# A change to a kernel

A Trainium2 kernel in raw Bass for eight cores. Each change is traced through the code before it is run; then its result is given, and at the end why.

## The inputs

From the reference program:

~~~python
kernel_name = 'mk_prb_d2_jaxref_r8_6cacd9'
~~~

The reference program's inputs, by name, type and shape, before any split over the cores:

~~~text
L0_attn_x: float32 [4, 1024, 128]
L0_attn_lambdas: float32 [6, 1, 1, 128]
L0_attn_k_A: float32 [128, 64]
L0_attn_k_B: float32 [64, 128]
L0_attn_g_A: float32 [128, 128]
L0_attn_g_B: float32 [128, 128]
L0_attn_w_A: float32 [128, 64]
L0_attn_w_B: float32 [64, 128]
L0_attn_w_miu: float32 [1, 1, 128]
L0_attn_a_A: float32 [128, 64]
L0_attn_a_B: float32 [64, 128]
L0_attn_a_time: float32 [1, 1, 128]
L0_attn_x_A: float32 [128, 192]
L0_attn_x_B: float32 [6, 32, 128]
L0_attn_x_miu: float32 [1, 1, 128]
L0_attn_x_time: float32 [2, 64]
L0_attn_gn_gamma: float32 [128]
L0_attn_gn_beta: float32 [128]
L0_attn_rW: float32 [128, 128]
L0_attn_kW: float32 [128, 128]
L0_attn_vW: float32 [128, 128]
L0_attn_oW: float32 [128, 128]
L0_ffn_Wr: float32 [128, 8]
L0_ffn_W1: float32 [8, 128, 192]
L0_ffn_W2: float32 [8, 192, 128]
L0_ffn_W3: float32 [8, 128, 192]
L1_attn_Wq: float32 [128, 128]
L1_attn_Wk: float32 [128, 128]
L1_attn_Wv: float32 [128, 128]
L1_attn_Wo: float32 [128, 128]
L1_ffn_shared_w1: float32 [512, 128]
L1_ffn_shared_w2: float32 [128, 512]
L1_ffn_experts_w1: float32 [8, 512, 128]
L1_ffn_experts_w2: float32 [8, 128, 512]
L1_ffn_gate_w: float32 [8, 128]
~~~

## The kernel

This version passes the check below. Parts that the changes do not touch are left out, as marked.

~~~python
from contextlib import ExitStack
import numpy as np
import concourse.bass as bass
from concourse import mybir
ALU = mybir.AluOpType
ACT = mybir.ActivationFunctionType
AX = mybir.AxisListType
F32 = mybir.dt.float32
F32R = mybir.dt.float32r
BF16 = mybir.dt.bfloat16
I32 = mybir.dt.int32
U32 = mybir.dt.uint32
NCORES = 8
P = 128
NC = 8
NB = NC // 2
TOK = NB * P
FIRST = NB - 1
NFULL = NC - FIRST
FTOK = NFULL * P
LN_EPS = 1e-5
NG = 6
MIXK = 32
LORA = 64
NH = 2
HS = P // NH
NU = NH * NC
GN_EPS = 1e-5 * NH
LEVELS = [1, 2, 4, 8, 16, 32, 64]
HALF = P // 2
MASKED_LEVELS = 5
NE = 8
HID0 = 192
K0 = NE * HID0 // P
PAIR_TILES = 2 * HID0 // P
H1 = 16
D1 = P // H1
WIN = 64
QUAD = 4
VW = D1 + 1
HPG = 32 // D1
NDUOS = NB * H1 // (2 * QUAD)
DUOS = H1 // (2 * QUAD)
MASKED = -1.0e30
NF = NE + 1
K1 = 4
PACKS = {
# ... lines 48 to 54 left out
MIX_A, MIX_B = "wkva", "rg"
WARM = [8, 4]
XD_ON_DVE = [(0, "w"), (0, "v")]
G_NO = {g: n for n, g in enumerate("rwkvag")}
ENDS = [(0, 3), (3, NFULL)]
PARTS = [(0, 3), (3, NFULL)]
PAST_GROUPS = {f"p{h}": [(c, h) for c in range(FIRST)] for h in range(NH)}
FULL_GROUPS = {**{f"c{FIRST}{h}": [(FIRST, h)] for h in range(NH)},
               **{f"c{c}{h}": [(c, h), (c + 1, h)] for h in range(NH) for c in range(NB, NC, 2)}}
GROUPS = {**PAST_GROUPS, **FULL_GROUPS}
TILE_GROUPS = [[g for g in GROUPS if GROUPS[g][0][0] < NB], [g for g in GROUPS if GROUPS[g][0][0] >= NB]]
HEAD_PAIRS = [[tuple(g for g in GROUPS if GROUPS[g][0][0] == c) for c in (0, FIRST)], [tuple(g for g in GROUPS if GROUPS[g][0][0] == c) for c in range(NB, NC, 2)]]
UNIT = {pair: u for u, pair in enumerate(pair for g in GROUPS.values() for pair in g)}
def turned(T):
    return [(u, 1 if u < len(PAST_GROUPS) * FIRST else 3) for u in range(8 * T, 8 * T + 8)]
def units(group):
    first = UNIT[GROUPS[group][0]]
    return slice(first, first + len(GROUPS[group]))
SPLIT_FROM = 3
AHEAD = 2
def split_no(kind, k):
    return 2 * (k - SPLIT_FROM) + (kind == "gate")
KEPT_PARTS = [(0, 0), (0, 1), (1, 0)]
PAUSE = {"grow": 24}
def cost(step):
    kind, arg = step[0], step[1:]
    if kind == "lev":
        return len(GROUPS[arg[1][0]]) * (2 if arg[0] > 1 and arg[1][0] in PAST_GROUPS else 4)
    if kind == "inv":
        return 9
    if kind in ("hid", "gate") and arg[0] >= SPLIT_FROM:
        return 6
    if kind in ("out", "out3"):
        return 14
    if kind in ("miu", "low", "proj", "hid", "gate", "hid3", "gate3", "tok", "turn", "normb"):
        return 16 if kind == "tok" or arg[-1] == "k" and kind == "proj" else 8
    if kind in tuple("XUSY"):
        return {"X": 5, "U": 3, "S": 3, "Y": 7}[kind]
    return 0
def weave(*lists):
    spread = []
    for i, steps in enumerate(lists):
        spans = [PAUSE[s[0]] if s[0] in PAUSE else cost(s) for s in steps]
        at = 0
        for n, s in enumerate(steps):
            at = sum(spans[:n]) + spans[n] / 2 if s[0] not in PAUSE else at
            spread.append((at / sum(spans), i, s))
    return [s for _, _, s in sorted(spread, key=lambda x: x[:2])]
def schedule():
    fill = []
    for j in range(NE // 2):
        for k in range(PAIR_TILES * j, PAIR_TILES * (j + 1)):
            fill += [("hid", k), ("gate", k)]
        fill += [("out", j, half) for half in range(2) if j < NE // 2 - 1]
    fill += [(kind, j) for j in range(K0 // 4) for kind in ("hid3", "gate3")]
    fill += [("out3", half) for half in range(2)]
    fill += [("out", NE // 2 - 1, 0)]
    later = [("out", j, 1) for j in (NE // 2 - 2, NE // 2 - 1)]
    fill = [step for step in fill if step not in later]
    for product in [step for step in fill if step[0] in ("hid", "gate") and step[1] >= SPLIT_FROM]:
        for ahead, part in ((AHEAD + 1, "w_hi"), (AHEAD, "w_lo")):
            at = fill.index(product)
            while ahead:
                at -= 1
                ahead -= fill[at][0] not in ("w_hi", "w_lo")
            fill.insert(at, (part, *product))
    def filler(n):
        taken = []
        while n:
            taken.append(fill.pop(0))
            n -= taken[-1][0] not in ("w_hi", "w_lo")
        return taken
    def inverse(T):
        return [("inv", T, n, k) for n in LEVELS[1:] for k in "VD"]
    def levels(T):
        s = []
        for L in LEVELS:
            if L == LEVELS[0]:
                s += [("lev", 0, pair) for pair in HEAD_PAIRS[T] if pair[0] in FULL_GROUPS]
            s += [("lev", L, pair) for pair in HEAD_PAIRS[T]] + [("grow", L, T)]
        return s
    s = [("stats", 0), ("xnT", 0), ("stats", 1), ("mixin", 0), ("mix", 0), ("xnT", 1), ("miu", 0, "k"), ("mixin", 1),
         ("miu", 0, "w"), ("miu", 0, "a"), ("low", 0, "k"), ("mix", 1), ("miu3", "r"), *filler(1), ("miu", 0, "v"),
         ("low", 0, "w"), *filler(2), ("low", 0, "a"), *filler(2), ("logit0",), ("route0",),
         ("proj", 0, "k"), ("proj", 0, "w"), ("proj", 0, "a"), *filler(1), ("proj", 0, "r"), ("norm", 0), *filler(1),
         ("miu3", "g"), ("miu", 1, "k"), *filler(1), ("normb", 0), ("x_parts",), ("low", 0, "g"), ("miu", 1, "w"),
         ("proj", 0, "v"), *filler(1), ("proj", 0, "g"), ("miu", 1, "a"), *filler(1), ("miu", 1, "r"), *filler(1),
         ("miu", 1, "v"), *filler(1), ("miu", 1, "g")]
    own = [("low", 1, g) for g in "kwag"] + [("proj", 1, "k"), *filler(1), ("proj", 1, "w"), ("proj", 1, "a"), *filler(1), ("norm", 1),
           ("proj", 1, "r"), ("proj", 1, "v"), ("proj", 1, "g")]
    s += weave(levels(0), own + filler(2) + [("normb", 1)])
    s += [("inv0", 0), *filler(2), ("turn", 0), ("tok", 0), *filler(1)]
    s += weave(levels(1), inverse(0), filler(6))
    s += [("inv0", 1), *filler(2), ("turn", 1), ("tok", 1), ("bonus",), *filler(2)]
    s += weave(inverse(1), [(k, c) for c in range(NB) for k in "XUS"], filler(7))
    s += [("Y", FIRST)]
    n = len(fill)
    s += [("X", NB), *filler(n // 4), ("U", NB), *filler(n // 4), ("S", NB), ("Y", NB),
          ("X", NB + 1), *filler(len(fill) // 2), ("U", NB + 1), *filler(len(fill)), ("S", NB + 1), ("Y", NB + 1), ("gn", 0),
          ("X", NB + 2), ("gn_root", 0), later[0], ("U", NB + 2), ("gn_scale", 0), ("S", NB + 2), ("Y", NB + 2),
          ("X", NB + 3), ("f1", 0, 0), ("f1", 0, 1), ("zT", 0), later[1], ("U", NB + 3), ("o", 0), ("ln1", 0), ("ln1_root", 0),
          ("Y", NB + 3), ("ln1_norm", 0), ("gn", 1), ("x1T", 0), ("gn_root", 1), ("gn_scale", 1), ("qk", 0)]
    assert not fill
    att = [("sc", 0)]
    for n in range(NDUOS):
        att += [("pt", n), ("sc", n + 1), ("av", n)] if n < NDUOS - 1 else [("pt", n), ("av", n)]
    own_att = [att[:3 * NDUOS // 2], att[3 * NDUOS // 2:]]
    ends = {0: [("v", 0)], 1: [("zT", 1)], 2: [("logit1", 0), ("o", 1)], 3: [("ln1", 1)], 4: [("route1", 0)], 5: [("ln1_norm", 1)],
            7: [("x1T", 1)], 8: [("qk", 1)], 10: [("v", 1)], 12: [("logit1", 1)], 13: [("route1", 1)]}
    last = [("ctx", 1), ("cT", 1), ("o1", 1)]
    pairs = NF * K1 // 2
    sums = []
    for p in range(2):
        for j in range(pairs + (1 - p)):
            if j < pairs:
                s.append(("h1", p, j))
            if j < pairs and j % 2:
                e = turn1("y1", p, j // 2) + 2
                if e < 2 * NF:
                    s.append(("f1", e // NF, e % NF))
            if j:
                s.append(("hid1", p, j - 1))
            if p and j >= pairs - 4:
                s, sums = s + sums, []
            if j % 2 and j > 1:
                s.append(("y1", p, j // 2 - 1))
                sums.append(("sum1", p, j // 2 - 1))
            if p == 0 and j % 2 == 0:
                s += ends.get(j, [])
            if (p, j) == (0, 5):
                s.append(("ln1_root", 1))
            if own_att[0] or p and own_att[1]:
                s.append(own_att[0 if own_att[0] else 1].pop(0))
            elif p and last and (last[0][0] != "o1" or j % 2 == 0):
                s.append(last.pop(0))
            if (p, j) == (0, pairs):
                s.append(("ctx", 0))
            if (p, j) == (1, 0):
                s += [("y1", 0, NF - 1), ("cT", 0)]
                sums.append(("sum1", 0, NF - 1))
            if not p or j < pairs - 4:
                s, sums = s + sums, []
            if (p, j) == (1, 1):
                s.append(("o1", 0))
            if p == 0 and j % 2:
                s += ends.get(j, [])
    s += [("hid1", 1, pairs - 1), *sums, ("y1", 1, NF - 1), ("sum1", 1, NF - 1)]
    assert not any(own_att) and not last
    return s
def own_chunks(p):
    lo, hi = PARTS[p]
    return max(lo - 1, 0), hi - 1
def turn1(kind, p, n):
    return p * (NF if kind == "y1" else NF * K1 // 2) + n
def banks_of(step):
    kind, arg = step[0], step[1:]
    if kind in ("xnT", "norm", "normb"):
        return [f"{kind}{arg[0]}"]
    if kind == "mix":
        return [f"mixA{arg[0]}", f"mixB{arg[0]}"]
    if kind in ("logit0", "bonus"):
        return [kind]
    if kind == "miu3":
        return [f"miu3{arg[0]}"]
    if kind in ("miu", "low"):
        return [f"{kind}{arg[0]}{arg[1]}"]
    if kind == "proj":
        return [f"{arg[1]}{arg[0]}"]
    if kind == "lev":
        return [f"lev{arg[0]}_{g}" for g in arg[1]]
    if kind == "inv":
        T, n, k = arg
        return [f"inv{T}_{n}{way}" for way in ("VT" if (n, k) == (HALF, "V") else k)]
    if kind == "turn":
        return [f"turn{arg[0]}{q}" for q in range(2)]
    if kind == "tok":
        return [f"ktok{arg[0]}", f"btok{arg[0]}"]
    if kind in tuple("XUSY"):
        return [f"{kind}{arg[0]}"]
    if kind in ("hid", "gate", "hid3", "gate3"):
        return [f"{kind[0]}{3 if kind[-1] == '3' else 0}_{arg[0]}"]
    if kind == "out":
        return [f"y0_{2 * arg[0] + odd}_{arg[1]}" for odd in range(2)]
    if kind == "out3":
        return [f"y3_{odd}_{arg[0]}" for odd in range(2)]
    if kind in ("zT", "o", "x1T", "logit1", "cT", "o1"):
        return [f"{kind}_{arg[0]}"]
    if kind == "qk":
        return [f"{g}_{arg[0]}" for g in ("q1", "k1")]
    if kind == "v":
        return [f"{g}_{arg[0]}" for g in ("v1", "v1p")]
    if kind in ("sc", "pt"):
        return [f"{kind}{arg[0]}_{i}" for i in range(2)]
    if kind == "av":
        return [f"av{p}" for p in range(2) if arg[0] == DUOS * own_chunks(p)[0]]
    if kind in ("h1", "y1"):
        return [f"{kind}_{turn1(*step)}"]
    return []
SECOND_BANKS = {"v1_0": 2, "v1p_0": 3, "zT_1": 4, "logit1_0": 0, "o_1": 7, "x1T_1": 7, "q1_1": 7, "k1_1": 1, "v1_1": 7, "v1p_1": 1, "logit1_1": 1,
                "cT_0": 1, "o1_0": 0, "cT_1": 0, "o1_1": 1}
def psum_plan(steps):
    plan, turn, second = [], 0, False
    for step in steps:
        second = second or step[0] == "h1"
        for name in banks_of(step):
            if name.startswith("sc"):
                bank = int(name[-1])
            elif name.startswith("pt"):
                bank = 2 + int(name[-1])
            elif name.startswith("av"):
                bank = 4
            elif name.startswith("h1_"):
                bank = 5 + int(name[3:]) % 2
            elif name.startswith("y1_"):
                bank = 7
            elif second:
                bank = SECOND_BANKS[name]
            else:
                bank = turn % 8
                turn += 1
            plan.append((name, bank))
    return plan
def build(nc, io, out):
    steps = schedule()
    plan = psum_plan(steps)
    bank_of, turn_of, turns, fill_of, fills_of = {}, {}, [0] * 8, {}, [0] * 8
    for name, b in plan:
        bank_of[name], turn_of[name], fill_of[name] = b, turns[b], fills_of[b]
        turns[b] += 1
        fills_of[b] += not name.startswith("av")
    with ExitStack() as ctx:
        def sb(name, shape, dt=F32):
            return ctx.enter_context(nc.sbuf_tensor(name, shape, dt))
        def sem(name):
            return ctx.enter_context(nc.semaphore(name))
        banks = [ctx.enter_context(nc.psum_tensor(f"bank{b}", [P, 512], F32)) for b in range(8)]
        bank_filled = [sem(f"bank_filled{b}") for b in range(8)]
        bank_taken = [sem(f"bank_taken{b}") for b in range(8)]
        def bank(name):
            return banks[bank_of[name]]
        def wait_free(eng, name):
            if turn_of[name]:
                eng.wait_ge(bank_taken[bank_of[name]], turn_of[name])
        def is_filled(name):
            return bank_filled[bank_of[name]], fill_of[name] + 1
        def is_taken(name):
            return bank_taken[bank_of[name]], turn_of[name] + 1
        def fills(name):
            return bank_filled[bank_of[name]], 1
        def takes(name):
            return bank_taken[bank_of[name]], 1
        def region(name, cols):
            whole, used = sb(name, [P, cols]), [0]
            def cut(*shape, rows=P):
                n = int(np.prod(shape))
                v = whole[0:rows, used[0]:used[0] + n]
                used[0] += n
                assert used[0] <= cols, (name, used[0], cols)
                if len(shape) == 2:
                    v = v.rearrange("p (a b) -> p a b", a=shape[0])
                if len(shape) == 3:
                    v = v.rearrange("p (a b c) -> p a b c", a=shape[0], b=shape[1])
                return v
            return cut
        pack, W = {}, {}
        for name, columns in PACKS.items():
            pack[name] = sb(f"pack_{name}", [P, sum(n for _, _, n in columns)])
            at = 0
            for key, rows_, n in columns:
                W[key] = pack[name][0:rows_, at:at + n]
                at += n
        F1_parts = sb("F1_parts", [P, 2, 2, K1 * P], F32R)
        x1_parts = sb("x1_parts", [P, 2, TOK], F32R)
        W_parts = F1_parts[:].rearrange("p e h c -> p (e h c)").rearrange("p (i h c) -> p i h c", h=2, c=P)
        x0_parts = x1_parts
        experts0 = region("experts0", 2 * NE * HID0 + K0 * P)
        W1, W3, W2 = experts0(NE * HID0), experts0(NE * HID0), experts0(K0, P)
        assert 2 * NE * HID0 + K0 * P == NF * K1 * P
        F2 = W1.tensor[:, 0:NF * K1 * P].rearrange("p (k d) -> p k d", d=P)
        ident = sb("ident", [P, P])
# ... lines 335 to 376 left out
        comb = [sb("comb0", [P, NFULL, NE])]
        neg_max = sb("neg_max", [P, 2, 2, QUAD])
        cut = region("xd_inv", 4 * NC * P)
        xd = cut(4, NC * P)
# ... lines 381 to 390 left out
        def chain_view(*shape):
            nonlocal at
            n = int(np.prod(shape))
            v = mix_tensor[:, at:at + n].rearrange("p (a b) -> p a b", a=shape[0])
            at += n
            assert at <= sum(sizes)
            return v
        k_tok, b_tok = chain_view(NC, P), chain_view(NC, P)
        inv = chain_view(NU // 2, HALF)
        X, U = chain_view(NU, HS), chain_view(NU, HS)
# ... lines 401 to 406 left out
        def F1_of(n0, n1):
            n, whole = K1 * P, mix_tensor if n0 < F1_first else xd_tensor
            first = 0 if n0 < F1_first else F1_first
            return whole[:, (n0 - first) * n:(n1 - first) * n]
# ... lines 411 to 418 left out
        A = cut(NU, 4, P)
        A_tensor, at1 = A.tensor, 0
        def layer1_view(*shape):
            nonlocal at1
            n = int(np.prod(shape))
            v = A_tensor[:, at1:at1 + n]
            at1 += n
            assert at1 <= NU * 4 * P
            if len(shape) == 2:
                v = v.rearrange("p (a b) -> p a b", a=shape[0])
            if len(shape) == 3:
                v = v.rearrange("p (a b c) -> p a b c", a=shape[0], b=shape[1])
            return v
# ... lines 432 to 434 left out
        v1, v1p = layer1_view(NB, H1, VW), layer1_view(NB, H1, VW)
        prob = bk[:].rearrange("p a (i c) -> p a i c", i=2)
        pT = ra[:].rearrange("p a (i c) -> p a i c", i=2)
        ctx1 = layer1_view(NB, P)
        cT = layer1_view(TOK)
        acc1 = layer1_view(NB, P)
        prob_inv = layer1_view(NB, H1)
        comb.append(layer1_view(NB, NE))
        xn = act0[:, 0, :].rearrange("p (b d) -> p b d", b=NB)
        x_in = [sem("x_past_in"), sem("x_own_in")]
# ... lines 445 to 450 left out
        def made(name, k):
            assert k >= 1
            if name not in counts:
                counts[name] = sem(name)
            return counts[name], k
        def makes(name):
            if name not in counts:
                counts[name] = sem(name)
            counted[name] = counted.get(name, 0) + 1
            return counts[name], 1
        def settle(eng):
            eng.sem_inc(settled, 1)
        def cols(b, n=P):
            return slice(b * n, (b + 1) * n)
        def rows(h):
            return slice(h * HS, (h + 1) * HS)
        def tile_cols(T):
            return slice(T * TOK, (T + 1) * TOK)
        def full_cols(T):
            return slice(0, P) if T == 0 else slice(P, FTOK)
        def full_as_window(T):
            return slice(FIRST * P, NB * P) if T == 0 else slice(TOK, 2 * TOK)
        def halves_decay(L, T):
            d = (decay[:] if L == 1 else block_decay[L][:])[:, T * TOK // L:(T + 1) * TOK // L]
            return d.rearrange("p (g h) -> p g h", h=2)
        def halves(t, L):
            return t.rearrange("p (g h t) -> p g h t", h=2, t=L)
        def first(t, L):
            return t.rearrange("p s (g h t) -> p s g h t", h=2, t=L)[:, :, :, 0, :]
        def second(t, L):
            return t.rearrange("p s (g h t) -> p s g h t", h=2, t=L)[:, :, :, 1, :]
        act_half, act_used_by, before = {}, {}, [None, None]
# ... lines 483 to 488 left out
        def key_cols(p):
            b0, b1 = own_chunks(p)
            return (WIN + b0 * P if p else 0), WIN + b1 * P
        def gn_apply(eng, p):
            lo, hi = ENDS[p]
            us, n = slice(2 * lo, 2 * hi), 2 * (hi - lo)
            eng.tensor_tensor(y[:, us], y[:, us], gn_mom[:, us, 0:1].broadcast_to([P, n, HS]), ALU.subtract).then_inc(*makes("y_step"))
        def gn_scale(eng, p):
            lo, hi = ENDS[p]
            us, n = slice(2 * lo, 2 * hi), 2 * (hi - lo)
            eng.wait_ge(*made("gn_scale", p + 1))
            eng.wait_ge(*made("y_step", 3 * p + 1))
            eng.tensor_tensor(y[:, us], y[:, us], gn_rstd[:, us].unsqueeze(2).broadcast_to([P, n, HS]), ALU.mult).then_inc(*makes("y_step"))
            eng.wait_ge(*made("y_step", 3 * p + 2))
            ym = y[:, us].rearrange("p (b h) d -> p b (h d)", h=NH)
            eng.wait_ge(*made("z_add_step", 4))
            eng.tensor_tensor(ym, ym, g_tok[:, lo:hi, :], ALU.mult).then_inc(*makes("y_step"))
            eng.wait_ge(*made("y_step", 3 * p + 3))
            eng.tensor_tensor(ym, ym, z_add[:, lo:hi, :], ALU.add).then_inc(*makes("z_ready"))
        def own_half(h):
            return rows(h), cols(h, HALF)
        W_SLOTS = W_parts.shape[1]
# ... lines 511 to 513 left out
        def _(sp):
# ... lines 515 to 528 left out
            out_chunks = out.rearrange("(c t) d -> t c d", t=P)
            for p, last in ((0, "o1_0"), (1, f"y1_{turn1('y1', 1, NF - 1)}")):
                b = slice(*own_chunks(p))
                sp.wait_ge(*is_taken(last))
# ... lines 533 to 535 left out
        def _(pool):
            n = 0
            def link(ins):
                nonlocal n
                n += 1
                ins.then_inc(const_step, 1)
                pool.wait_ge(const_step, n)
# ... lines 543 to 557 left out
            for m, L in enumerate(LEVELS):
                G = P // (2 * L)
# ... lines 560 to 564 left out
            def second_half_masks():
                for h in range(2):
                    r, at = own_half(h)
                    link(pool.tensor_copy(own_mask[r], level_mask[r, 0:len(LEVELS) - 1, cols(h, HALF // 2)]))
                    link(pool.tensor_copy(own_ident[r], ident[r, at]))
                for m, L in enumerate(LEVELS[:MASKED_LEVELS]):
                    G, v = P // (2 * L), late_mask[:, m, :].rearrange("p (g t) -> p g t", t=L)
                    link(pool.memset(v, 1.0))
                    link(pool.affine_select(out=v, in_=v, compare_op=ALU.is_ge, fill=0.0, base=-L,
                                            pattern=[[-2 * L, G], [0, L]], channel_multiplier=1))
                    link(pool.affine_select(out=v, in_=v, compare_op=ALU.is_ge, fill=0.0, base=2 * L - 1,
                                            pattern=[[2 * L, G], [0, L]], channel_multiplier=-1))
# ... lines 577 to 598 left out
            def step(kind, *arg):
# ... lines 600 to 612 left out
                if kind == "normb":
                    T = arg[0]
# ... lines 615 to 622 left out
                if kind == "grow":
                    L, T = arg
# ... lines 625 to 629 left out
                    G, F = TOK // (2 * L), P // (2 * L)
# ... lines 631 to 660 left out
                if kind == "f1":
# ... lines 662 to 669 left out
                    pool.tensor_tensor(lo, F1_of(n, n + 1), hi, ALU.subtract).then_inc(*makes("F1_split"))
                if kind == "qk" and arg[0] == 0:
                    pool.wait_ge(*is_filled("q1_0"))
                    for v in (v1, v1p):
                        pool.memset(v.rearrange("p b h d -> p (b h) d")[:, :, D1:VW], 1.0).then_inc(*makes("ones_ready"))
                if kind == "inv0":
                    T = arg[0]
# ... lines 677 to 690 left out
        def _(act):
            act.wait_ge(front_consts, 1)
            def bring(function):
                act.activation(table_bait[:], ident[:, 0:1], function)
            bring(ACT.Sqrt)
            def copy(dst, src, name):
                act.wait_ge(*is_filled(name))
                act.activation(dst, src, ACT.Copy).then_inc(*takes(name))
# ... lines 699 to 711 left out
            def step(kind, *arg):
# ... lines 713 to 722 left out
                if kind == "stats":
                    T = arg[0]
                    act.wait_ge(*made("norm_var0", T + 1))
                    act.activation(rstd[:, NB * T:NB * T + NB], rstd[:, NB * T:NB * T + NB], ACT.Sqrt).then_inc(*makes("norm_root0"))
                if kind == "xnT":
                    T = arg[0]
                    copy(xnT[:, 1 + T * TOK:1 + (T + 1) * TOK], bank(f"xnT{T}")[:], f"xnT{T}")
                if kind == "mix":
                    T = arg[0]
# ... lines 732 to 735 left out
                    act.activation(mixB[:, n], bank(f"mixB{T}")[0:2 * MIXK, 0:n.stop - n.start], ACT.Tanh).then_inc(*takes(f"mixB{T}"))
                if kind in ("route0", "route1"):
                    L, p, (b0, b1) = kind[-1], *((arg[0], own_chunks(arg[0])) if arg else (0, (0, NFULL)))
                    act.wait_ge(*made("gap_ready" + L, p + 1))
                    act.activation(top_exp[:, b0:b1], top_gap[:, b0:b1], ACT.Exp).then_inc(*makes("top_exp" + L))
                if kind == "low":
                    T, g = arg
# ... lines 743 to 746 left out
                if kind == "proj":
# ... lines 748 to 752 left out
                    if g == "w":
                        act.activation(decay[:, at], bank(name)[:], ACT.Sigmoid, bias=W["w_miu"]).then_inc(*takes(name))
                    if g == "k":
                        act.activation(k_raw[:, at], bank(name)[:], ACT.Copy)
                        act.activation(k_sq[:, at], bank(name)[:], ACT.Square).then_inc(*takes(name))
                    if g == "a":
                        act.activation(bk[:, 1, at], bank(name)[:], ACT.Sigmoid, bias=W["a_time"]).then_inc(*takes(name))
                    if g == "v":
                        act.activation(v_tok[:, NB * T:NB * T + NB, :].rearrange("p b d -> p (b d)"), bank(name)[:], ACT.Copy).then_inc(*takes(name))
# ... lines 762 to 765 left out
                if kind == "norm":
                    T = arg[0]
# ... lines 768 to 771 left out
                if kind == "normb":
                    T = arg[0]
# ... lines 774 to 778 left out
                if kind == "inv" and arg[2] == "V":
                    T, n, _ = arg
                    us, r = slice(8 * T, 8 * T + 8), slice(0, HALF if n == HALF else P)
                    copy(V[r, us, :].rearrange("p u t -> p (u t)"), bank(f"inv{T}_{n}V")[r, :], f"inv{T}_{n}V")
                    if n == HALF:
                        act.wait_ge(*is_taken(f"inv{T}_{n // 2}D"))
                        act.wait_ge(*made(f"inv_whole{T}", 1))
                        for h in range(2):
                            r, at = own_half(h)
                            act.activation(invT[r, us, at], own[r, us, :], ACT.Copy).then_inc(*makes(f"inv_whole{T}"))
                if kind == "turn":
                    T = arg[0]
                    act.wait_ge(*made("inv_base", 2 * (T + 1)))
                    for q in range(2):
                        name = f"turn{T}{q}"
                        act.wait_ge(*is_filled(name))
                        for i, (u, which) in enumerate(turned(T)[4 * q:4 * q + 4]):
                            ins = act.activation(A[:, u, which, :], bank(name)[:, cols(i)], ACT.Copy)
                        ins.then_inc(*takes(name))
                if kind == "tok":
                    T = arg[0]
                    copy(k_tok[:, NB * T:NB * T + NB, :].rearrange("p b d -> p (b d)"), bank(f"ktok{T}")[:], f"ktok{T}")
                    copy(b_tok[:, NB * T:NB * T + NB, :].rearrange("p b d -> p (b d)"), bank(f"btok{T}")[:], f"btok{T}")
                if kind == "bonus":
                    copy(bonus[:], bank("bonus")[:, 0:NH * NFULL], "bonus")
                if kind in ("X", "U"):
                    c = arg[0]
                    dst = (X if kind == "X" else U)[:, 2 * c:2 * c + 2, :].rearrange("p u d -> p (u d)")
                    copy(dst, bank(f"{kind}{c}")[:, 0:P], f"{kind}{c}")
                if kind == "Y":
                    f = arg[0] - FIRST
                    copy(y[:, 2 * f:2 * f + 2, :].rearrange("p u d -> p (u d)"), bank(f"Y{arg[0]}")[:, 0:P], f"Y{arg[0]}")
                if kind in ("hid", "hid3"):
                    k = arg[0]
                    name = f"h{'3' if kind == 'hid3' else '0'}_{k}"
                    act.wait_ge(*is_filled(name))
                    if act_used_by[name]:
                        act.wait_ge(*is_taken(act_used_by[name]))
                    act.activation(act0[:, act_half[name], :], bank(name)[:], ACT.Silu).then_inc(*takes(name))
                if kind == "gn" and arg[0] == 0:
                    bring(ACT.Sqrt)
                if kind == "gn_root":
                    lo, hi = ENDS[arg[0]]
                    act.wait_ge(*made("gn_var", arg[0] + 1))
                    act.activation(gn_rstd[:, 2 * lo:2 * hi], gn_rstd[:, 2 * lo:2 * hi], ACT.Sqrt).then_inc(*makes("gn_root"))
                    if arg[0] == len(ENDS) - 1:
                        bring(ACT.Exp)
                if kind == "zT":
                    lo, hi = ENDS[arg[0]]
                    copy(zT[:, lo * P:hi * P], bank(f"zT_{arg[0]}")[:, 0:(hi - lo) * P], f"zT_{arg[0]}")
                if kind == "ln1_root":
                    lo, hi = ENDS[arg[0]]
                    act.wait_ge(*made("norm_var1", arg[0] + 1))
                    act.activation(rstd[:, lo:hi], rstd[:, lo:hi], ACT.Sqrt).then_inc(*makes("norm_root1"))
                if kind == "x1T":
                    lo, hi = PARTS[arg[0]]
                    skip = P - WIN if lo == 0 else 0
                    b0, b1 = own_chunks(arg[0])
                    act.wait_ge(*is_filled(split_names[-1]))
                    act.wait_ge(*is_filled(f"x1T_{arg[0]}"))
                    act.activation(x1_parts[:, 0, b0 * P:b1 * P], bank(f"x1T_{arg[0]}")[:, (1 + b0 - lo) * P:(hi - lo) * P], ACT.Copy).then_inc(*makes("x1_rounded"))
                    copy(x1nT[:, lo * P + skip - (P - WIN):hi * P - (P - WIN)], bank(f"x1T_{arg[0]}")[:, skip:(hi - lo) * P], f"x1T_{arg[0]}")
                if kind == "qk":
                    p = arg[0]
                    b0, b1 = own_chunks(p)
                    n = (b1 - b0) * P
                    act.wait_ge(*made("attention_consts", 1))
                    act.wait_ge(*is_filled(f"q1_{p}"))
                    src = bank(f"q1_{p}")[:, 0:n].rearrange("p (w t) -> p w t", t=WIN)
                    for j in range(HPG):
                        ins = act.activation(q1[:, 2 * b0:2 * b1, j // 2, cols(j % 2, WIN)], src, ACT.Copy, scale=group_head[:, j:j + 1])
                    ins.then_inc(*takes(f"q1_{p}"))
                    k0, k1 = key_cols(p)
                    copy(kT1[:, k0:k1], bank(f"k1_{p}")[:, 0:k1 - k0], f"k1_{p}")
                if kind == "v":
                    p = arg[0]
                    b0, b1 = own_chunks(p)
                    n = (b1 - b0) * P
                    for v, name in ((v1, f"v1_{p}"), (v1p, f"v1p_{p}")):
                        copy(v[:, b0:b1].rearrange("p b h d -> p (b h) d")[:, :, 0:D1], bank(name)[:, 0:n].rearrange("p (h d) -> p h d", d=D1), name)
                if kind == "sc":
                    n = arg[0]
                    if n == 0:
                        act.wait_ge(*is_filled(f"Y{NC - 1}"))
                    for i in range(2):
                        act.wait_ge(*made("neg_max_ready", 2 * n + i + 1))
                        if n >= 2:
                            act.wait_ge(*is_filled(f"pt{n - 2}_{i}"))
                        for u in range(QUAD):
                            ins = act.activation(prob[:, n % 2, i, cols(u)], bank(f"sc{n}_{i}")[:, cols(u)], ACT.Exp, bias=neg_max[:, n % 2, i, u:u + 1])
                        ins.then_inc(*takes(f"sc{n}_{i}"))
                if kind == "h1":
                    i = turn1(kind, *arg)
                    act.wait_ge(*is_filled(f"h1_{i}"))
                    if i >= 2:
                        act.wait_ge(*is_taken(f"h1_{i - 2}"))
                    act.activation(act0[:, i % 2, :], bank(f"h1_{i}")[:], ACT.Tanh, scale=0.5).then_inc(*makes("tanh_done"))
                if kind == "cT":
                    b0, b1 = own_chunks(arg[0])
                    copy(cT[:, b0 * P:b1 * P], bank(f"cT_{arg[0]}")[:, 0:(b1 - b0) * P], f"cT_{arg[0]}")
            for s in steps:
                step(*s)
        @block.vector
        def _(dve):
            dve.wait_ge(front_consts, 1)
            def norm_stats(layer, src, lo, hi):
                for b in range(lo, hi):
                    dve.bn_stats(stats[:, b, :], src(b)).then_inc(*makes(f"norm_stats{layer}"))
                for b in range(lo, hi):
                    dve.wait_ge(*made(f"norm_stats{layer}", b + 1))
                    settle(dve)
                    dve.bn_aggr(moments[:, b, :], stats[:, b, :]).then_inc(*makes(f"norm_moments{layer}"))
                dve.wait_ge(*made(f"norm_moments{layer}", hi))
                dve.tensor_scalar(rstd[:, lo:hi], moments[:, lo:hi, 1], LN_EPS, None, ALU.add).then_inc(*makes(f"norm_var{layer}"))
            def norm_apply(layer, src, dst, lo, hi, turn, ready):
                dve.wait_ge(*made(f"norm_root{layer}", turn))
                dve.reciprocal(rstd[:, lo:hi], rstd[:, lo:hi]).then_inc(*makes(f"norm_rstd{layer}"))
                dve.wait_ge(*made(f"norm_rstd{layer}", turn))
                for b in range(lo, hi):
                    dve.tensor_scalar(dst(b), src(b), moments[:, b, 0:1], rstd[:, b:b + 1], ALU.subtract, ALU.mult).then_inc(*makes(ready))
            def largest(name, layer, p, b0, b1):
                L, nb, b = str(layer), b1 - b0, slice(b0, b1)
                dve.wait_ge(*is_filled(name))
                dve.tensor_copy(logits[:, b], bank(name)[:, 0:nb * NE].rearrange("p (b e) -> p b e", b=nb)).then_inc(*takes(name))
                dve.wait_ge(*is_taken(name))
                settle(dve)
                for i in range(b0, b1):
                    ins = dve.max(top[:, i, :], logits[:, i, :])
                ins.then_inc(*makes("top_ready" + L))
                dve.wait_ge(*made("top_ready" + L, 3 * p + 1))
                settle(dve)
                for i in range(b0, b1):
                    ins = dve.max_index(top_at[:, i, :], top[:, i, :], logits[:, i, :])
                ins.then_inc(*makes("top_ready" + L))
                dve.tensor_tensor(top_gap[:, b], top[:, b, 1], top[:, b, 0], ALU.subtract).then_inc(*makes("gap_ready" + L))
                dve.wait_ge(*made("top_ready" + L, 3 * p + 2))
                dve.tensor_copy(top_atf[:, b], top_at[:, b]).then_inc(*makes("top_ready" + L))
            def route(layer, p, b0, b1):
                L, nb, b = str(layer), b1 - b0, slice(b0, b1)
                dve.wait_ge(*made("top_exp" + L, p + 1))
                dve.tensor_scalar(top_sum[:, b], top_exp[:, b], 1.0, 1.0 + layer, ALU.add, ALU.mult).then_inc(*makes("top_w_step" + L))
                dve.wait_ge(*made("top_w_step" + L, 3 * p + 1))
                dve.reciprocal(top_w[:, 0, b], top_sum[:, b]).then_inc(*makes("top_w_step" + L))
                dve.wait_ge(*made("top_w_step" + L, 3 * p + 2))
                dve.tensor_tensor(top_w[:, 1, b], top_w[:, 0, b], top_exp[:, b], ALU.mult).then_inc(*makes("top_w_step" + L))
                dve.wait_ge(*made("top_ready" + L, 3 * p + 3))
                for j in range(2):
                    ins = dve.tensor_tensor(hot[:, j, b], expert_no[:].unsqueeze(1).broadcast_to([P, nb, NE]),
                                            top_atf[:, b, j:j + 1].broadcast_to([P, nb, NE]), ALU.is_equal)
                ins.then_inc(*makes("hot_step" + L))
                dve.wait_ge(*made("hot_step" + L, 2 * p + 1))
                dve.wait_ge(*made("top_w_step" + L, 3 * p + 3))
                for j in range(2):
                    ins = dve.tensor_tensor(hot[:, j, b], hot[:, j, b], top_w[:, j, b].unsqueeze(2).broadcast_to([P, nb, NE]), ALU.mult)
                ins.then_inc(*makes("hot_step" + L))
                dve.wait_ge(*made("hot_step" + L, 2 * p + 2))
                dve.tensor_tensor(comb[layer][:, b], hot[:, 0, b], hot[:, 1, b], ALU.add).then_inc(*makes("comb_ready" + L))
            def early_level(L, g):
                m, name, u = LEVELS.index(L) if L else 0, f"lev{L}_{g}", units(g)
                dve.wait_ge(consts, 1)
                dve.wait_ge(*is_filled(name))
                if L == 0:
                    dst = A[:, u].rearrange("p u (q s) t -> p (u q) s t", s=2)[:, :, 0, :]
                    n = dst.shape[1]
                    mask = ident[:].bitcast(I32).unsqueeze(1).broadcast_to([P, n, P])
                    src = bank(name)[:, 0:n * P].rearrange("p (s t) -> p s t", s=n)
                elif g in PAST_GROUPS:
                    n = 2 * len(GROUPS[g])
                    mask = late_mask[:, m, :].bitcast(I32).rearrange("p (g t) -> p g t", t=L).unsqueeze(1)
                    dst = A[:, u].rearrange("p u (q s) (g h t) -> p u q s g h t", s=2, h=2, t=L)[:, :, :, 1, :, 0, :]
                    src = bank(name)[:, 0:n * HALF].rearrange("p (u q g t) -> p u q g t", q=2, g=P // (2 * L), t=L)
# ... lines 950 to 969 left out
            def step(kind, *arg):
# ... lines 971 to 981 left out
                if kind == "stats":
                    T = arg[0]
                    dve.wait_ge(x_in[T], 16)
                    norm_stats(0, lambda b: x_tile[:, b, :], NB * T, NB * T + NB)
                if kind == "xnT":
                    T = arg[0]
# ... lines 988 to 990 left out
                if kind == "mixin":
                    T = arg[0]
# ... lines 993 to 1002 left out
                if kind == "route0":
                    route(0, 0, 0, NFULL)
                if kind == "logit1":
                    largest(f"logit1_{arg[0]}", 1, arg[0], *own_chunks(arg[0]))
                if kind == "route1":
                    route(1, arg[0], *own_chunks(arg[0]))
                if kind == "miu":
# ... lines 1010 to 1022 left out
                if kind == "proj" and arg[1] == "w":
                    T = arg[0]
                    dve.wait_ge(*is_taken(f"w{T}"))
                    dve.tensor_scalar(decay[:, tile_cols(T)], decay[:, tile_cols(T)], 2.0 ** -115, float(np.exp(-0.5)), ALU.max, ALU.mult).then_inc(*makes("decay_ready"))
                if kind == "norm":
                    T = arg[0]
# ... lines 1029 to 1036 left out
                if kind == "normb":
                    T = arg[0]
# ... lines 1039 to 1051 left out
                if kind == "grow":
                    L, T = arg
# ... lines 1054 to 1062 left out
                if kind == "inv0":
                    T = arg[0]
# ... lines 1065 to 1195 left out
                if kind == "ln1_norm":
                    p = arg[0]
                    lo, hi = ENDS[p]
                    norm_apply(1, lambda b: acc0[:, b, :], lambda b: x1n[:, b, :], lo, hi, p + 1, "x1n_ready")
                if kind == "x1T":
                    b0, b1 = own_chunks(arg[0])
                    dve.wait_ge(*made("x1_rounded", arg[0] + 1))
                    dve.wait_ge(*is_taken(f"x1T_{arg[0]}"))
                    dve.tensor_tensor(x1_parts[:, 1, b0 * P:b1 * P], x1nT[:, WIN + b0 * P:WIN + b1 * P], x1_parts[:, 0, b0 * P:b1 * P],
                                      ALU.subtract).then_inc(*makes("x1_split"))
                if kind == "sc":
                    n = arg[0]
                    for i in range(2):
                        dve.wait_ge(*is_filled(f"sc{n}_{i}"))
                        if n >= 2:
                            dve.wait_ge(*is_taken(f"sc{n - 2}_{i}"))
                        dve.tensor_reduce(neg_max[:, n % 2, i, :], bank(f"sc{n}_{i}")[:].rearrange("p (u s) -> p u s", u=QUAD),
                                          AX.X, ALU.max, negate=True).then_inc(*makes("neg_max_ready"))
                if kind == "pt":
                    n = arg[0]
                    if n == 0:
# ... lines 1217 to 1219 left out
                    for i in range(2):
                        dve.wait_ge(*is_filled(f"pt{n}_{i}"))
                        dve.tensor_copy(pT[:, n % 2, i, :], bank(f"pt{n}_{i}")[:]).then_inc(*takes(f"pt{n}_{i}"))
                if kind == "hid1":
                    p, j = arg
# ... lines 1225 to 1247 left out
                if kind == "ctx":
                    p = arg[0]
                    b0, b1 = own_chunks(p)
                    av = bank(f"av{p}")[:, 0:(b1 - b0) * H1 * VW].rearrange("p (h d) -> p h d", d=VW)
                    inv_sum = prob_inv[:, b0:b1, :].rearrange("p b h -> p (b h)").unsqueeze(2)
                    dve.wait_ge(*made("av_done", DUOS * b1))
                    dve.reciprocal(inv_sum, av[:, :, D1:VW]).then_inc(*makes("prob_inv_ready"))
                    dve.wait_ge(*made("prob_inv_ready", p + 1))
                    dve.tensor_tensor(ctx1[:, b0:b1, :].rearrange("p b (h d) -> p (b h) d", d=D1), av[:, :, 0:D1],
                                      inv_sum.broadcast_to([P, (b1 - b0) * H1, D1]), ALU.mult).then_inc(*takes(f"av{p}"))
                if kind == "o1":
                    p = arg[0]
# ... lines 1260 to 1267 left out
        def _(pe):
            pe.wait_ge(front_consts, 1)
            def mm(dst, lhsT, rhs, start=True, stop=True, onto=False):
                return pe.matmul(dst, lhsT, rhs, start=start, stop=stop, skip_group_check=onto)
            def keep_warm(n):
                for _ in range(n):
                    mm(banks[7][:, 0:P], ident[:], ident[:])
            keep_warm(WARM[0])
            def step(kind, *arg):
                if kind == "xnT":
                    T = arg[0]
# ... lines 1279 to 1283 left out
                if kind == "mix":
                    T = arg[0]
# ... lines 1286 to 1344 left out
                if kind == "norm":
                    T = arg[0]
# ... lines 1347 to 1352 left out
                if kind == "normb":
                    T = arg[0]
# ... lines 1355 to 1357 left out
                if kind == "lev":
                    L, pair = arg
                    T = 0 if pair[0] in TILE_GROUPS[0] else 1
# ... lines 1361 to 1384 left out
                if kind == "turn":
                    T = arg[0]
# ... lines 1387 to 1426 left out
                if kind == "tok":
                    T = arg[0]
# ... lines 1429 to 1509 left out
                    def product(odd, i, k, lo, hi, **flags):
                        tile0 = PAIR_TILES * pairs[i]
                        lhsT = hid3[lo:hi, tile0 + k, :] if of_past else hid[lo:hi, arg[0] % 2, k, cols(2 * half + i)]
                        return mm(bank(names[odd])[:, cols(i)], lhsT, W2[lo:hi, tile0 + k, :], onto=True, **flags)
# ... lines 1514 to 1531 left out
                if kind == "o":
# ... lines 1533 to 1538 left out
                    ins.then_inc(*fills(f"o_{p}"))
                if kind == "x1T":
                    p = arg[0]
                    lo, hi = PARTS[p]
# ... lines 1543 to 1546 left out
                    ins.then_inc(*fills(f"x1T_{p}"))
                if kind == "logit1":
                    p = arg[0]
                    b0, b1 = own_chunks(p)
# ... lines 1551 to 1555 left out
                    ins.then_inc(*fills(f"logit1_{p}"))
                if kind == "qk":
                    p = arg[0]
                    b0, b1 = own_chunks(p)
# ... lines 1560 to 1566 left out
                if kind == "v":
                    p = arg[0]
                    b0, b1 = own_chunks(p)
                    for name, shift in ((f"v1_{p}", WIN), (f"v1p_{p}", 0)):
# ... lines 1571 to 1573 left out
                        ins.then_inc(*fills(name))
                if kind == "sc":
                    n = arg[0]
                    b, part = n // DUOS, 0 if n // DUOS < own_chunks(0)[1] else 1
# ... lines 1578 to 1581 left out
                    for i in range(2):
                        wait_free(pe, f"sc{n}_{i}")
                        mm(bank(f"sc{n}_{i}")[:], fold[:], mask[:].rearrange("p w s -> p (w s)").unsqueeze(1).broadcast_to([P, 2, 2 * P]))
                    for u in range(QUAD):
                        p, w = u // 2, u % 2
                        for i in range(2):
                            r = cols(2 * (n % DUOS) + i, 32)
                            ins = mm(bank(f"sc{n}_{i}")[:, cols(u)], q1[r, 2 * b + w, p, :], kT1[r, b * P + WIN * w:(b + 1) * P + WIN * w],
                                     start=False, onto=True)
                            if u == QUAD - 1:
                                ins.then_inc(*fills(f"sc{n}_{i}"))
                if kind == "pt":
                    n = arg[0]
                    for i in range(2):
                        pe.wait_ge(*is_taken(f"sc{n}_{i}"))
                        wait_free(pe, f"pt{n}_{i}")
                        for u in range(QUAD):
                            ins = pe.transpose(bank(f"pt{n}_{i}")[:, cols(u)], prob[:, n % 2, i, cols(u)], ident[:])
                        ins.then_inc(*fills(f"pt{n}_{i}"))
                if kind == "av":
                    n = arg[0]
                    b, part = n // DUOS, 0 if n // DUOS < own_chunks(0)[1] else 1
                    b0 = own_chunks(part)[0]
                    if n == DUOS * b0:
                        wait_free(pe, f"av{part}")
                        pe.wait_ge(*made("ones_ready", 2))
                    pe.wait_ge(*is_taken(f"v1p_{part}"))
                    for i in range(2):
                        pe.wait_ge(*is_taken(f"pt{n}_{i}"))
                        for p in range(2):
                            for j in range(2):
                                head = QUAD * (2 * (n % DUOS) + i) + 2 * p + j
                                for w, values in ((0, v1p), (1, v1)):
                                    turned_p = pT[:, n % 2, i, cols(2 * p + w)]
                                    ins = mm(bank(f"av{part}")[cols(w, WIN), cols(H1 * (b - b0) + head, VW)], turned_p[:, cols(j, WIN)], values[:, b, head, :])
                    ins.then_inc(*makes("av_done"))
                if kind == "h1":
# ... lines 1619 to 1642 left out
                if kind == "cT":
                    p = arg[0]
                    b0, b1 = own_chunks(p)
                    pe.wait_ge(*is_taken(f"av{p}"))
                    wait_free(pe, f"cT_{p}")
                    for b in range(b0, b1):
# ... lines 1649 to 1660 left out
def kernel(**inputs):
# ... lines 1662 to 1670 left out
    def own_rows(g):
        group = MIX_A if g in MIX_A else MIX_B
        i, m = group.index(g), mixes.index(G_NO[g])
        wide = np.zeros((len(group) * MIXK, P), np.float32)
        wide[i * MIXK:(i + 1) * MIXK] = x_B[m * MIXK:(m + 1) * MIXK]
        return wide
# ... lines 1677 to 1684 left out
    def packed(name, **more):
        got = {**named, **more}
        return np.concatenate([np.concatenate([got[k], np.zeros((P - r, n), np.float32)]) if r < P else got[k]
                               for k, r, n in PACKS[name]], axis=1)
# ... lines 1689 to 1697 left out
    for core in range(NCORES):
# ... lines 1699 to 1701 left out
        laid = {"x": window, "pack_attn": packed("attn", halo=halo), **shared}
        maps.append({f"in_{n}": np.ascontiguousarray(v) for n, v in laid.items()})
    nc = _bacc.Bacc("TRN2", target_bir_lowering=False, num_devices=NCORES)
    io = {n.removeprefix("in_"): nc.dram_tensor(n, v.shape, mybir.dt.from_np(v.dtype), kind="ExternalInput").ap()
          for n, v in maps[0].items()}
    out = nc.dram_tensor("out", (TOK, P), F32, kind="ExternalOutput").ap()
# ... lines 1708 to 1711 left out
~~~

## The check

Each version is built for the chip and then run in the instruction-level simulator with its race detector on. The run must end, and the outputs must be finite and agree with the reference within bounds. A version can fail by a data race, a semaphore race, a deadlock, NaN or inf, wrong values, a read of memory that it has not written, or a refusal by the build. The simulator fills memory that was never written with NaN and refuses most reads of bytes that still belong to an earlier tile. The race detector takes semaphore waits and drains, with what follows from them, as order. Queue order serves between TensorE's matmuls and transposes, except in the row-tile case below; on another engine it does not order a compute instruction's write after an earlier compute instruction's read, whatever the distance. It also counts as data races, when nothing orders them, two engines on one PSUM bank and 32-partition quadrant, reads included; two matmuls from different row tiles of one tiling mode into one bank and quadrant; and two Pool instructions in which different Q7 cores both read or both write the same 16 partitions, the cores being counted from each operand's start partition. A wait on an engine's compute instruction covers its earlier compute instructions. Most reads of SBUF or PSUM bytes last written under another tensor's name are refused, padding included.

## Change 1, to the kernel above

~~~diff
--- before.py
+++ after.py
@@ -155,12 +155,13 @@
           ("X", NB + 3), ("f1", 0, 0), ("f1", 0, 1), ("zT", 0), later[1], ("U", NB + 3), ("o", 0), ("ln1", 0), ("ln1_root", 0),
           ("Y", NB + 3), ("ln1_norm", 0), ("gn", 1), ("x1T", 0), ("gn_root", 1), ("gn_scale", 1), ("qk", 0)]
     assert not fill
-    att = [("sc", 0)]
+    att = []
     for n in range(NDUOS):
-        att += [("pt", n), ("sc", n + 1), ("av", n)] if n < NDUOS - 1 else [("pt", n), ("av", n)]
-    own_att = [att[:3 * NDUOS // 2], att[3 * NDUOS // 2:]]
+        att += [[("sc", n), ("exp", n, 0)], [("exp", n, 1)] + [("av", n - 1)] * (n > 0), [("pt", n)]]
+    att.append([("av", NDUOS - 1)])
+    own_att = [att[:3 * (NDUOS // 2 + 1)], att[3 * (NDUOS // 2 + 1):]]
     ends = {0: [("v", 0)], 1: [("zT", 1)], 2: [("logit1", 0), ("o", 1)], 3: [("ln1", 1)], 4: [("route1", 0)], 5: [("ln1_norm", 1)],
-            7: [("x1T", 1)], 8: [("qk", 1)], 10: [("v", 1)], 12: [("logit1", 1)], 13: [("route1", 1)]}
+            9: [("x1T", 1)], 11: [("qk", 1)], 13: [("v", 1)], 15: [("logit1", 1)], 16: [("route1", 1)]}
     last = [("ctx", 1), ("cT", 1), ("o1", 1)]
     pairs = NF * K1 // 2
     sums = []
@@ -184,7 +185,7 @@
             if (p, j) == (0, 5):
                 s.append(("ln1_root", 1))
             if own_att[0] or p and own_att[1]:
-                s.append(own_att[0 if own_att[0] else 1].pop(0))
+                s += own_att[0 if own_att[0] else 1].pop(0)
             elif p and last and (last[0][0] != "o1" or j % 2 == 0):
                 s.append(last.pop(0))
             if (p, j) == (0, pairs):
@@ -250,8 +251,8 @@
     if kind in ("h1", "y1"):
         return [f"{kind}_{turn1(*step)}"]
     return []
-SECOND_BANKS = {"v1_0": 2, "v1p_0": 3, "zT_1": 4, "logit1_0": 0, "o_1": 7, "x1T_1": 7, "q1_1": 7, "k1_1": 1, "v1_1": 7, "v1p_1": 1, "logit1_1": 1,
-                "cT_0": 1, "o1_0": 0, "cT_1": 0, "o1_1": 1}
+SECOND_BANKS = {"v1_0": 2, "v1p_0": 3, "zT_1": 4, "logit1_0": 2, "o_1": 7, "x1T_1": 7, "q1_1": 7, "k1_1": 2, "v1_1": 7, "v1p_1": 3, "logit1_1": 2,
+                "cT_0": 3, "o1_0": 2, "cT_1": 0, "o1_1": 1}
 def psum_plan(steps):
     plan, turn, second = [], 0, False
     for step in steps:
@@ -856,17 +857,16 @@
                     n = (b1 - b0) * P
                     for v, name in ((v1, f"v1_{p}"), (v1p, f"v1p_{p}")):
                         copy(v[:, b0:b1].rearrange("p b h d -> p (b h) d")[:, :, 0:D1], bank(name)[:, 0:n].rearrange("p (h d) -> p h d", d=D1), name)
-                if kind == "sc":
-                    n = arg[0]
+                if kind == "exp":
+                    n, i = arg
                     if n == 0:
                         act.wait_ge(*is_filled(f"Y{NC - 1}"))
-                    for i in range(2):
-                        act.wait_ge(*made("neg_max_ready", 2 * n + i + 1))
-                        if n >= 2:
-                            act.wait_ge(*is_filled(f"pt{n - 2}_{i}"))
-                        for u in range(QUAD):
-                            ins = act.activation(prob[:, n % 2, i, cols(u)], bank(f"sc{n}_{i}")[:, cols(u)], ACT.Exp, bias=neg_max[:, n % 2, i, u:u + 1])
-                        ins.then_inc(*takes(f"sc{n}_{i}"))
+                    act.wait_ge(*made("neg_max_ready", 2 * n + i + 1))
+                    if n >= 2:
+                        act.wait_ge(*is_filled(f"pt{n - 2}_{i}"))
+                    for u in range(QUAD):
+                        ins = act.activation(prob[:, n % 2, i, cols(u)], bank(f"sc{n}_{i}")[:, cols(u)], ACT.Exp, bias=neg_max[:, n % 2, i, u:u + 1])
+                    ins.then_inc(*takes(f"sc{n}_{i}"))
                 if kind == "h1":
                     i = turn1(kind, *arg)
                     act.wait_ge(*is_filled(f"h1_{i}"))
~~~

### Trace

1. The hunks in order.
   - `schedule`: `att` becomes a list of step lists. The new kind `exp` has args (n, i). `own_att` is cut at 15. The `ends` entries for x1T/qk/v/logit1/route1 of part 1 move to j = 9, 11, 13, 15, 16.
   - The pop becomes `s += ...pop(0)`.
   - `SECOND_BANKS`: logit1_0 0→2, k1_1 1→2, v1p_1 1→3, logit1_1 1→2, cT_0 1→3, o1_0 0→2.
   - ACT: the `sc` block becomes `exp`, one half per step. It touches prob, neg_max, banks 0/1, `neg_max_ready`, and the pt fills.

2. Constants: NB=4, NC=8, NDUOS=8, DUOS=2, pairs=18, own_chunks = (0,2) and (2,4). `att` has 3·8+1 = 25 entries. `own_att[0]` has 3·5 = 15, popped at p=0, j=0..14. `own_att[1]` has 10, popped at p=1, j=0..9. `last` follows: ctx 1 at j=10, cT 1 at j=11, o1 1 at j=12 (even). j reaches 17, so `assert not any(own_att) and not last` holds.

3. Resulting order, p=0.
   - j=0: v 0, sc0, exp(0,0). j=1: exp(0,1), zT 1. j=2: logit1 0, o 1, pt0. j=3: sc1, exp(1,0). j=4: exp(1,1), av0. j=5: pt1.
   - j=9: sc3, exp(3,0), then x1T 1. j=10: exp(3,1), av2. j=11: pt3, then qk 1. j=12: sc4, exp(4,0). j=13: exp(4,1), av3, then v 1. j=14: pt4. j=15: logit1 1. j=16: route1 1. j=18: ctx 0.
   - p=1, j=0: sc5, exp(5,0), y1(0,8), cT 0. j=1: exp(5,1), av4, o1 0. j=2: pt5. j=8: pt7. j=9: av7.

4. Does `exp` take a bank by mistake? `banks_of(("exp", n, i))` matches no branch, "exp" not being in `tuple("XUSY")`, and returns []. `sc` still names sc{n}_0 and sc{n}_1, so the plan and the users agree.

5. Bank 2 by turns in the second phase: v1_0, logit1_0, pt0_0, pt1_0, pt2_0, pt3_0, k1_1, pt4_0, logit1_1, o1_0, pt5_0, pt6_0, pt7_0. Can a fill wait for a taker that comes later?
   - logit1_0 needs v1_0 taken: ACT, j=0, ahead of exp(0,0).
   - pt0_0 needs logit1_0 taken: DVE `largest` at j=2, ahead of DVE's pt0.
   - pt4_0 needs k1_1 taken: ACT, j=11.
   - o1_0 needs logit1_1 taken: DVE, j=15.
   - pt5_0 needs o1_0 taken: DVE, one step group earlier. No cycle.

6. Bank 3: v1p_0, pt0_1..pt3_1, v1p_1, pt4_1, cT_0, pt5_1... v1p_1 at j=13 needs pt3_1 taken by DVE at j=11. cT_0 needs pt4_1 taken, j=14, and `is_taken("av0")` from ctx 0 at j=18. pt5_1 needs cT_0 copied by ACT at p=1, j=0. All are earlier steps.

7. Banks 0 and 1 hold only sc0..sc7 and then cT_1/o1_1. `wait_free(pe, "sc{n}_i")` asks for sc{n-1}_i taken. The later half, exp(n-1,1), stands at entry 3n-2 of `att` and sc n at entry 3n.

8. Could mixed ACT and DVE increments on `bank_taken[2]` be a semaphore race? Each taker waits for its own fill, and PE fills a name only after the preceding count, wherever `wait_free` is printed. The fill blocks of logit1, qk, v and o1 are partly left out, so their waits are not seen. The printed helpers all look the bank up by name, and a changed bank number follows through them. `sp` waits `is_taken("o1_0")`, whose number is recomputed on bank 2.

9. neg_max: DVE's `sc` step still makes both halves, counts 2n+1 and 2n+2, and ACT waits `2 * n + i + 1`. For n=4, i=1 that is 10, the tenth reduce. The rewrite at n waits `is_taken(sc{n-2}_i)`, attached to the last exp of that half. DVE's reduce and ACT's exp share a bank but the count orders them. The Trainium skill's PSUM page counts even two reads of one bank and quadrant as a collision, so this wait matters, and it is kept.

10. prob: exp(n,i) writes slot n%2 after `is_filled(pt{n-2}_i)`. PE's pt n waits `is_taken(sc{n}_i)` for both i. exp(0,0) has the Y7 wait, and exp(0,1) follows it on the same queue with the wait already passed. The waits of the removed block all reappear.

11. pT: av n-1 precedes pt n directly, with sc n before both. DVE overwrites slot n%2 at pt n; its last reader is av n-2. For n=2, av0 (j=4) is before pt2 (j=8) on PE, and DVE waits `is_filled("pt2_i")`. The Trainium skill's TensorE page has matmuls complete in program order, so that fill covers av0. For n=7, av5 (p=1 j=4) precedes pt7 (j=8). Meanwhile av n waits `is_taken(pt{n}_i)`. Could av n-1 read a slot pt n is filling? Slots (n-1)%2 and n%2 differ.

12. Part 1 data: sc4 (j=12) reads kT1 up to column 448 and q1 blocks 4 and 5, written by qk 1 at j=11. Its waits lie in left-out lines; the step order is right. The k1_1 copy covers columns 320..575, while sc3 reads at most up to 320, so an in-flight sc3 is disjoint. av4 at p=1 j=1 waits `is_taken("v1p_1")`, and ACT's v1_1 copy is earlier than v1p_1's. av3 belongs to part 0 and needs only v 0.

13. Bank 4: zT_1, av0, av1. ctx 0 waits av_done 4, reached at av3 (j=13), no longer after ctx in step order. av4 opens av1 after `wait_free`, which needs ctx 0's take. ctx 1 waits 8, reached at av7 at j=9, before ctx 1 at j=10.

14. Bank 7: x1T_1 at j=9 is appended after y1(0,3) and its sum1; q1_1 at j=11 after y1(0,4) and sum1; v1_1 at j=13 after y1(0,5). All are after their takers. h1(1,0) first needs the x1_parts of part 1, and x1T 1 at j=9 is well before. route1 1 at j=16 needs logit1 1 at j=15, and its comb is first used in p=1. The `top_ready1` counts keep the order p=0 then p=1.

15. Row tiles: the 32-row matmuls stay in banks 0/1. The printed pt transposes in banks 2/3 use full rows, and handovers go through takes. No new size appears: k1_1 has 256 columns. No new SBUF tensor appears.

16. Weighing: no fault is found in the printed lines. The riskiest new access is the pt5/o1_0/logit1 sharing of bank 2, closed by `wait_free` with per-name turns recomputed from the steps. The splitting of exp is closed by `neg_max_ready` and `is_filled(pt{n-2}_i)`. What remains open is left-out waits that might lean on the old order. The forecast is a pass.

Verdict before the run: it passes the check (chance of passing: 88 in 100).

### Result

The version passed the check. It also gave the right result on a Trainium2 chip.

## Why change 1 passed

A near version deadlocked:

~~~text
DeadlockException: Deadlock detected!
simulate(): machine quiescent with 10 timeline(s) still parked — deadlock:
  Core 0: PE waits for ACT, ACT waits for PE.
  Core 0: PE is stuck at I-4447 (Matmult, kernel.py:1649): bank_taken1 (Sem109) is 33 and must be >= 34. ACT I-987 (Activation, kernel.py:699) would add 1, but ACT is stuck at it; 4 more instructions would add to it.
  Core 0: ACT is stuck at I-987 (Activation, kernel.py:699): bank_filled1 (Sem101) is 34 and must be >= 35. PE I-4448 (Matmult, kernel.py:1649) would add 1, but comes 1 instruction after I-4447, where PE is stuck; 3 more instructions would add to it.
[cut]
~~~

From that version to this one:

~~~diff
--- before.py
+++ after.py
@@ -252,6 +252,6 @@
         return [f"{kind}_{turn1(*step)}"]
     return []
-SECOND_BANKS = {"v1_0": 2, "v1p_0": 3, "zT_1": 4, "logit1_0": 0, "o_1": 7, "x1T_1": 7, "q1_1": 7, "k1_1": 2, "v1_1": 7, "v1p_1": 3, "logit1_1": 2,
-                "cT_0": 1, "o1_0": 0, "cT_1": 0, "o1_1": 1}
+SECOND_BANKS = {"v1_0": 2, "v1p_0": 3, "zT_1": 4, "logit1_0": 2, "o_1": 7, "x1T_1": 7, "q1_1": 7, "k1_1": 2, "v1_1": 7, "v1p_1": 3, "logit1_1": 2,
+                "cT_0": 3, "o1_0": 2, "cT_1": 0, "o1_1": 1}
 def psum_plan(steps):
     plan, turn, second = [], 0, False
~~~

The rule comes from the code: a fill of a bank waits for the previous occupant's take, and PE and ACT each follow the one step list in order. The change leaves half 1 of the scores open across steps. `("sc", n), ("exp", n, 0)` is one group and `("exp", n, 1)` comes in the next.

At p=1, j=0 the list reads sc5, exp(5,0), y1(0,8), cT 0. exp(5,1) and av4 follow at j=1. With `"cT_0": 1`, PE's cT_0 matmul needs sc5_1 taken, which only exp(5,1) does. In ACT's order that comes after `copy(cT[...], ...)`, which waits for the cT_0 fill.

The message fits this: PE needs bank_taken1 at 34 and finds 33, while ACT needs bank_filled1 at 35 and finds 34. The fill comes from I-4448, one instruction behind PE's stuck I-4447. The message names no step, but its lines do. Change 1 adds one line above the ACT block and removes one inside it, so line 1649 is the first line inside PE's `cT` loop, and line 699 is the activation in ACT's `copy`. cT_1 is in bank 0, so the product in bank 1 is cT_0. The remaining counts agree: after cT_0, four takes (sc5_1, sc6_1, sc7_1, o1_1) and three fills (sc6_1, sc7_1, o1_1) are still to come in bank 1. In the base kernel one `sc` step on ACT took both halves, so no half stayed open.

Here `"cT_0": 3` puts cT_0 behind pt4_1, which DVE takes at p=0, j=14. Bank 1 then holds only scores until o1_1, after exp(7,1). logit1_0 and o1_0 moved as well. In bank 0 they would follow sc0_0 and sc5_0, which exp(0,0) and exp(5,0) have already taken, and the message shows no fault there.

The trace in hindsight. The forecast was right. Steps 6 and 7 decided it: cT_0 follows pt4_1 in bank 3, and banks 0 and 1 carry only scores until cT_1 and o1_1. Step 16 ranks the pt5/o1_0/logit1 sharing as riskiest, but the near run points at cT_0 against the open sc5_1, which no step spells out. Step 8 rested on left-out fill blocks for logit1, qk, v and o1. Step 12 rested on left-out waits in `sc`. The pass settles those doubts for the simulator, and the right result on the chip is separate evidence.

To carry over. When one engine's step that releases two PSUM banks is split across a step list, list every product placed between the halves and check that none is assigned the bank still held, since the same engine may have to copy that product before it can release the bank.
